# Graph layer: normalised node gather, edge messages, windowed sums, two-layer MLP

A Trainium2 kernel in Tile, and a series of changes to it. Each change is traced through the code, then its result is given.

The kernel normalises the node rows, keeps them in `h_rows` and as fp16 high and low parts in `hp`, forms relu(h[src] + edge_attr) per edge, sums by destination into `z`, and applies a two-layer MLP with a residual. Edges are handled in sets of one or two groups of up to 768. Half the columns of a paired group are gathered by GpSimd DMA into the ring `xgs`, while the others are picked on TensorE by one-hot matmuls into `pick_banks` and added into `eas` by `decode`. Each `both_units(k)` interleaves generators for VectorE work with three rounds of matmuls, and sums an earlier set's messages into 32-column windows. Tile's tracked reads and writes supply the semaphores, so the order in which the generators emit instructions decides which value a read sees.

## The inputs

The reference program's inputs, by name, type and shape:

~~~text
x: float32 [6250, 64]
src: int32 [206250]
dst: int32 [206250]
edge_attr_64: float32 [206250, 64]
L0_gnn_W1: float32 [64, 64]
L0_gnn_b1: float32 [64]
L0_gnn_W2: float32 [64, 64]
L0_gnn_b2: float32 [64]
~~~

## The kernel

This version passes the check below. Parts that the changes do not touch are left out, as marked.

~~~python
from contextlib import ExitStack
import concourse.bass as bass
import concourse.tile as tile
from concourse import mybir
from concourse.bass import ds
from concourse.masks import make_identity
from concourse._compat import with_exitstack
F32 = mybir.dt.float32
I32 = mybir.dt.int32
I16 = mybir.dt.int16
BF16 = mybir.dt.bfloat16
F16 = mybir.dt.float16
AF = mybir.ActivationFunctionType
ALU = mybir.AluOpType
AX = mybir.AxisListType
DVE = mybir.EngineType.DVE
N, E, D = 6250, 206250, 64
P = 128
G = 6
GE = P * G
NG = E // GE
TE = E - NG * GE
TP, TG = 71, 6
assert TP * TG == TE
TJ = 3
TD = TJ * P - (TE - P)
C = NG * G
CT = TJ + 1
CP = C + G
W = 32
WB = 512
R = 4
NB = N // (P * R)
TN = N - NB * P * R
EPS = 1e-5
AB = 4
RV = 2
H = 3
PP, RR = 128, 49
NP = PP * RR
assert (PP - 1) * RR < N <= NP
LASTR = N - (PP - 1) * RR
PARTS, BB = 24, 2
S = 32
J = P // S
assert PARTS * BB == RR - 1 and PP == P and PARTS % J == 0
Q = PARTS * S // P
XH = 25
CUTS = [0, 13, 25, 37, 49]
assert CUTS[-1] == RR and XH in CUTS
RAW = 3
F0 = 5
SETS = 3
RG = 2 * SETS
HEAD = 2 * RG - 1
assert (NG + 1 - F0) % HEAD == 0 and SETS == 3
GROUPS = []
for g in range(F0, NG + 1, HEAD):
    GROUPS += [(g, g + 1), (g + 2,), (g + 3, g + 4), (g + 5, g + 6), (g + 7, g + 8), (g + 9, g + 10)]
KS = len(GROUPS)
KD = KS // 2
WHOLE = [gs[0] for gs in GROUPS if len(gs) == 1]
NCH = KS // SETS
CC = SETS * 2 * H
BIAS, STEP, AMONG = 4096, 512, 1024
QW = Q // 2
PLACED = [0, 2, 6, 22, 38, NCH]
RING, AHEAD, EAS = 11, 9, 4
UP, FINE = 2.0 ** 12, 2.0 ** 11
ONE_LESS = 1 - 2.0 ** -24
NUDGE, ODD = 0.12 * 2.0 ** -12, 0.35 * 2.0 ** -12
CHECKS = [NG // 4, NG // 2, 3 * NG // 4, NG - 12]
READY = [min(NG, -(-E * P * R * (c + 1) // (N * GE)) + 1) for c in range(NB)]
# ... lines 74 to 88 left out
):
    nc = tc.nc
    ctx.enter_context(tc.manual_schedule())
    const = ctx.enter_context(tc.tile_pool(name="const", bufs=1))
    work = ctx.enter_context(tc.tile_pool(name="work", bufs=2))
    rank = ctx.enter_context(tc.tile_pool(name="rank", bufs=2))
    dram = ctx.enter_context(tc.tile_pool(name="dram", bufs=1, space=bass.MemoryType.DRAM))
    psum = ctx.enter_context(tc.tile_pool(name="psum", bufs=2, space=bass.MemoryType.PSUM))
    src_sb = const.tile([P, CP], I32, name="src_sb")
    dst_sb = const.tile([P, CP], I32, name="dst_sb")
    FIRST = (F0 + HEAD) * G
    nc.sync.dma_start(out=src_sb[:, :FIRST], in_=src_main[:, :FIRST])
    ln_stack = ExitStack()
    lnp = ln_stack.enter_context(tc.tile_pool(name="ln", bufs=2))
    assert (PP - 1) * RR + XH <= N
    xs = [lnp.tile([PP, n, D], F32, name=f"x{i}", bufs=1) for i, n in enumerate((XH, RR - XH))]
    def x_rows(r, n):
        i = r // XH
        return xs[i][:, r - i * XH:r - i * XH + n]
    eps_sb = const.tile([P, 1], F32, name="eps_sb")
    nc.vector.memset(eps_sb, EPS)
    def x_load(eng, p0, p1, r0, r1, n0):
        i = r0 // XH
        eng.dma_start(out=xs[i][p0:p1, r0 - i * XH:r1 - i * XH].rearrange("p r d -> p (r d)"),
                      in_=bass.AP(tensor=x.tensor, offset=x.offset + n0 * D,
                                  ap=[[RR * D, p1 - p0], [1, (r1 - r0) * D]]))
# ... lines 115 to 122 left out
    warm = const.tile([P, 1], F32, name="warm")
    nc.scalar.activation(warm, eps_sb, AF.Sqrt)
    def tail_load(t_sb, tail):
        flat = tail.rearrange("p j -> (p j)")
        nc.sync.dma_start(out=t_sb[:, CP - CT:CP - 1], in_=flat[:TJ * P].rearrange("(p j) -> p j", j=TJ))
        nc.sync.dma_start(out=t_sb[:, CP - 1:], in_=flat[TE - P:].rearrange("(p j) -> p j", j=1))
    nc.vector.memset(src_sb[:, C:CP - CT], 0.0)
    nc.vector.memset(dst_sb[:, C:CP - CT], 0.0)
    w1_sb = const.tile([P, D], F32, name="w1_sb")
    w2_sb = const.tile([P, D], F32, name="w2_sb")
    b1_sb = const.tile([P, 1], F32, name="b1_sb")
    b2_sb = const.tile([P, D], F32, name="b2_sb")
    ident = lnp.tile([P, P], F32, name="ident", bufs=1)
    make_identity(nc, ident)
    slots = const.tile([P, W], F32, name="slots")
    nc.gpsimd.iota(slots, pattern=[[1, W]], base=1, channel_multiplier=0,
                   allow_small_or_imprecise_dtypes=True)
    ones = const.tile([P, P], F32, name="ones")
    nc.vector.memset(ones, 1.0)
    from0 = const.tile([P, S, H], F16, name="from0")
    nc.gpsimd.iota(from0, pattern=[[1, S], [0, H]], base=AMONG, channel_multiplier=0, allow_small_or_imprecise_dtypes=True)
    ident_b = const.tile([P, P], BF16, name="ident_b")
    nc.vector.tensor_copy(ident_b, ident)
    from_b = const.tile([P, PARTS, H], F16, name="from_b")
    nc.gpsimd.iota(from_b, pattern=[[1, PARTS], [0, H]], base=BIAS // STEP, channel_multiplier=0,
                   allow_small_or_imprecise_dtypes=True)
    ident_h = const.tile([P, P], F16, name="ident_h")
    nc.vector.tensor_copy(ident_h, ident)
    ones_b = const.tile([P, P], F16, name="ones_b")
    nc.vector.memset(ones_b, 1.0)
    ahead_h = const.tile([P, P], F16, name="ahead_h")
    nc.vector.tensor_scalar_mul(ahead_h, ident, float(AMONG))
    upper = const.tile([P, P], F16, name="upper")
    nc.gpsimd.affine_select(out=upper, in_=ones_b, compare_op=ALU.is_gt, fill=0.0, base=0,
                            pattern=[[1, P]], channel_multiplier=-1)
    ids = const.tile([P, Q], F32, name="ids")
    for j in range(J):
        nc.gpsimd.iota(ids[j * S:(j + 1) * S], pattern=[[STEP * J, Q]], base=BIAS + STEP * j + AMONG,
                       channel_multiplier=1, allow_small_or_imprecise_dtypes=True)
    quarter = const.tile([P, 1], F32, name="quarter")
    for j in range(J):
        nc.vector.memset(quarter[j * S:(j + 1) * S], float(j))
    nodes_of = const.tile([P, BB + 1], F32, name="nodes_of")
    nc.gpsimd.iota(nodes_of, pattern=[[PP, BB + 1]], base=1, channel_multiplier=1, allow_small_or_imprecise_dtypes=True)
    hp = const.tile([PP, RR, 2, D], F16, name="hp")
    h_rows = dram.tile([NP, D], F32, name="h_rows")
    z = const.tile([P, N + W], F32, name="z")
    zero = const.tile([P, 1], F32, name="zero")
    nc.vector.memset(zero, 0.0)
    nc.vector.memset(z[:D, N:], 0.0)
    eas = [const.tile([P, 2, G, D], F32, name=f"ea{i}") for i in range(EAS)]
    xgs = [const.tile([P, 2, H, D], F32, name=f"xg{i}") for i in range(RING)]
    RAWS = (F0 + 1) // 2
    set_of = {g: (k, i) for k, gs in enumerate(GROUPS) for i, g in enumerate(gs)}
    set_of.update((g, (g // 2 - RAWS, g % 2)) for g in range(F0))
    def ring(ts, g):
        k, i = set_of[g]
        return ts[(k + RAWS) % len(ts)][:, i]
    raws = {}
    def rows_of(g):
        if g >= F0:
            return ring(xgs, g)
        if g not in raws:
            raws[g] = lnp.tile([P, G, D], F32, name="xr", bufs=F0)
        return raws[g]
    def attr_load(ea, g):
        if g < NG:
            nc.sync.dma_start(out=ea.rearrange("p j d -> p (j d)"),
                              in_=edge_attr[g * GE:(g + 1) * GE, :].rearrange("(p j) d -> p (j d)", j=G))
        else:
            nc.sync.dma_start(out=ea[:, G - CT:G - 1].rearrange("p j d -> p (j d)"),
                              in_=edge_attr[C * P:(C + TJ) * P, :].rearrange("(p j) d -> p (j d)", j=TJ))
            nc.sync.dma_start(out=ea[:, G - 1, :], in_=edge_attr[E - P:, :])
    beats, paces = [], []
    beat = mybir.DependencyInfo(mybir.DependencyClass.Sync, mybir.DependencyReason.ANTI)
    def gather(xg, idx, n, rows, behind=()):
        for j in range(n):
            it = nc.gpsimd.indirect_dma_start(
                out=xg[:, j, :], out_offset=None, in_=rows[:, :],
                in_offset=bass.IndirectOffsetOnAxis(ap=idx[:, j:j + 1], axis=0))
            if j >= n - len(behind):
                tc.add_manual_dep(it.ins, behind[j - n + len(behind)].ins.name, beat, reason="pace")
    def first_col(g):
        return 0 if g < NG else G - CT
    def pool_cols(g):
        return G if g < F0 else 0 if g in WHOLE else G - H
    def fetch(g, behind=()):
        lo, hi = first_col(g), pool_cols(g)
        if hi:
            gather(rows_of(g)[:, lo:], src_sb[:, g * G + lo:g * G + hi], hi - lo, x if g < RAW else h_rows, behind[lo:])
    def load(g, behind=()):
        attr_load(ring(eas, g), g)
        fetch(g, behind)
    def attr_set(k):
        gs = GROUPS[k]
        if len(gs) == 2 and gs[1] < NG:
            g = gs[0]
            nc.sync.dma_start(out=eas[(k + RAWS) % EAS].rearrange("p g j d -> p g (j d)"),
                              in_=edge_attr[g * GE:(g + 2) * GE, :].rearrange("(g p j) d -> p g (j d)", g=2, j=G))
        else:
            for g in gs:
                attr_load(ring(eas, g), g)
    pending = [(g, j) for k in range(AHEAD, KS) for g in GROUPS[k] for j in range(first_col(g), pool_cols(g))]
    assert all(5 * (set_of[g][0] - RING + 1) <= n for n, (g, j) in enumerate(pending))
    def fetch_next(behind):
        if pending:
            g, j = pending.pop(0)
            gather(rows_of(g)[:, j:], src_sb[:, g * G + j:], 1, h_rows, [behind])
    for g in range(RAW):
        load(g)
    tail_load(dst_sb, dst_tail)
    tail_load(src_sb, src_tail)
    part = const.tile([P, NCH, CC], F16, name="part")
    node = const.tile([P, NCH, CC], F16, name="node")
    assert PARTS <= S
    assert 3 * CC * max(to - c for c, to in zip(PLACED, PLACED[1:])) <= 2 * WB
    def in_all(t, n):
        return t[:, :n].unsqueeze(1).to_broadcast([P, RG, n, H])
    def over(t, n):
        return t.rearrange("p (g j) -> p g j", j=H).unsqueeze(2).to_broadcast([P, RG, n, H])
    def stretches(t_sb, c0, c1):
        g0 = F0 + c0 // 2 * HEAD
        t = t_sb[:, g0 * G:(g0 + (c1 - c0) // 2 * HEAD) * G].rearrange("p (e g j) -> p e g j", g=HEAD, j=G)
        return ((t[:, :, :2, G - H:], 0, slice(0, 2)),
                (t[:, :, 2:3].rearrange("p e o (g j) -> p e (o g) j", j=H), 0, slice(2, 4)),
                (t[:, :, 3:RG - 1, G - H:], 0, slice(4, RG)),
                (t[:, :, RG - 1:, G - H:], 1, slice(0, RG)))
    def places(c0, c1):
        n = c1 - c0
        held = [work.tile([P, WB], F32, name="ow").bitcast(I16) for _ in range(2)]
        def at(i):
            return held[i // 3][:, i % 3 * n * CC:][:, :n * CC].rearrange("p (c s) -> p c s", s=CC)
        own, off, row, second, third = at(0), at(1), at(3), at(4), at(5).bitcast(F16)
        for src, w, gs in stretches(src_sb, c0, c1):
            nc.vector.tensor_copy(own.rearrange("p c s -> p (c s)")
                                  .rearrange("p (e w g j) -> p e w g j", w=2, g=RG, j=H)[:, :, w, gs], src)
            yield
        nc.vector.tensor_scalar(row, own, 1.0 / RR, 0.5 / RR + 0.5, op0=ALU.mult, op1=ALU.add)
        yield
        nc.vector.scalar_tensor_tensor(off, row, float(-RR), own, op0=ALU.mult, op1=ALU.add)
        yield
        it = nc.vector.tensor_scalar(second, off, 1.0 / PARTS, (RR + 0.5) / PARTS - 0.5, op0=ALU.mult, op1=ALU.add)
        if c0 == 2:
            paces.append(it)
        yield
        nc.vector.scalar_tensor_tensor(node[:, c0:c1], second, float(PP), row, op0=ALU.mult, op1=ALU.add)
        yield
        nc.vector.tensor_scalar(third, second, float(BB), quarter[:, 0:1], op0=ALU.is_equal, op1=ALU.mult)
        yield
        nc.vector.scalar_tensor_tensor(off, second, float(-PARTS), off, op0=ALU.mult, op1=ALU.add)
        yield
        it = nc.vector.scalar_tensor_tensor(part[:, c0:c1], off, float(RR + BIAS // STEP), third, op0=ALU.add, op1=ALU.add)
        if c0 == 2:
            paces.append(it)
    spot_rows = dram.tile([NCH * CC, P], BF16, name="spot_rows")
    made = {}
    ats, marks, holds, ranks, spot_i = {}, {}, {}, {}, {}
    def rank_at(c):
        ats[c] = rank.tile([P, RG, PARTS, H], F16, name="at")
        nc.vector.tensor_tensor(ats[c], over(part[:, c], PARTS), in_all(from_b, PARTS), ALU.is_equal)
    def rank_count(c):
        ps = psum.tile([P, RG, PARTS, H], F32, name="rows", bufs=1)
        at = ats[c]
        nc.tensor.matmul(ps, upper, at, start=True, stop=False)
        nc.tensor.matmul(ps, ahead_h, at, start=False, stop=False)
        for d in range(1, H):
            last = nc.tensor.matmul(ps[:, :, :, d:], ones_b, at[:, :, :, :H - d], start=False, stop=(d == H - 1))
        if c < 3:
            beats.append(last)
        made[c] = ps
    def rank_of(c):
        ranks[c] = rank.tile([P, CC], F16, name="rank_of")
        with nc.allow_low_precision("a rank and AMONG make a whole number below 2048"):
            nc.vector.tensor_reduce(ranks[c].rearrange("p (g j) -> p g j", j=H),
                                    made.pop(c).rearrange("p g m j -> p g j m"), AX.X, ALU.max)
        yield
        spot_i[c] = rank.tile([P, CC], I16, name="spot_i")
        it = nc.vector.scalar_tensor_tensor(spot_i[c], part[:, c], float(STEP), ranks[c], op0=ALU.mult, op1=ALU.add)
        if c == 0:
            paces.append(it)
    mark_rows = [const.tile([P, RG, S, H], F16, name=f"marks{i}") for i in range(2)]
    for t in mark_rows:
        nc.vector.memset(t, 0.0)
    def rank_marks(c):
        marks[c] = mark_rows[c % 2]
        nc.vector.tensor_tensor(marks[c][:, :, :PARTS], ats.pop(c), over(node[:, c], PARTS), ALU.mult)
    def rank_holds(c):
        holds[c] = rank.tile([P, RG, S, H], F16, name="holds", bufs=1)
        it = nc.vector.tensor_tensor(holds[c], over(ranks[c], S), in_all(from0, S), ALU.is_equal)
        if c == 0:
            paces.append(it)
    def rank_fits(c):
        rk = ranks.pop(c).rearrange("p (g j) -> p g j", j=H)
        pieces = ((0, 2, G - H), (2, 4, 0), (4, RG, G - H)) if c % 2 == 0 else ((0, RG, G - H),)
        for u, to, c0 in pieces:
            g = GROUPS[c * SETS + u // 2][0]
            if c0:
                mine = slot[:, g * G:(g + to - u) * G].rearrange("p (g j) -> p g j", j=G)[:, :, c0:]
            else:
                mine = slot[:, g * G:(g + 1) * G].rearrange("p (g j) -> p g j", j=H)
            nc.vector.scalar_tensor_tensor(mine, rk[:, u:to], float(AMONG + S), mine, op0=ALU.is_lt, op1=ALU.mult)
            yield
    def rank_turn(c):
        turned = psum.tile([CC, P], BF16, name="rows", bufs=1)
        nc.tensor.transpose(turned, spot_i.pop(c).bitcast(BF16), ident_b)
        made[c] = turned
    def rank_turned(c):
        turned = made.pop(c)
        sp = rank.tile([CC, P], BF16, name="sp")
        nc.scalar.copy(sp, turned)
        nc.sync.dma_start(out=spot_rows[c * CC:(c + 1) * CC, :], in_=sp)
    lines = {}
    def source(c):
        n = RG // 2
        ps = psum.tile([n * S, 2, n * S], F32, name="rows", bufs=1)
        mk, oh = marks.pop(c), holds.pop(c)
        for u in range(2):
            for t in range(H):
                row = lambda a: a[:, u * n:(u + 1) * n, :, t].rearrange("p g s -> p (g s)")
                last = nc.tensor.matmul(ps[:, u], row(mk), row(oh), start=(t == 0), stop=(t == H - 1))
        if c < 2:
            beats.append(last)
        made[c] = ps
    def sourced(c):
        ps, n = made.pop(c), RG // 2
        col = rank.tile([PARTS, RG * S], I16, name="source")
# ... lines 349 to 352 left out
        if not odd:
            lines[e] = dram.tile([SETS, PARTS, 4 * S], I16, name="source_row", bufs=3)
# ... lines 355 to 359 left out
    half_banks = [psum.tile([P, 512], F32, name=f"half{i}", bufs=1) for i in range(3)]
    pick_banks = [psum.tile([P, 2, 512], F32, name=f"pick{i}", bufs=1) for i in range(2)]
# ... lines 362 to 364 left out
    def next_turn():
        turns_made[0] += 1
        return turns[turns_made[0] % 4]
    def ln_head(r, n):
        xv = x_rows(r, n)
        s = lnp.tile([PP, n], F32, name="ln_s")
        nc.vector.tensor_reduce(s, xv, AX.X, ALU.add)
        nc.vector.tensor_scalar_mul(s, s, 1.0 / D)
        nc.vector.tensor_tensor(xv, xv, s.unsqueeze(2).to_broadcast([PP, n, D]), ALU.subtract)
        sq = lnp.tile([PP, n, D], F32, name="ln_sq")
        nc.scalar.activation(sq, xv, AF.Square)
        return r, n, sq
    def ln_var(r, n, sq):
        v = lnp.tile([PP, n], F32, name="ln_v")
        nc.vector.tensor_reduce(v, sq, AX.X, ALU.add)
        nc.scalar.activation(v, v, AF.Sqrt, bias=eps_sb[:PP], scale=1.0 / D)
        return r, n, v
    def ln_rows(r, n, v):
        h = x_rows(r, n)
        nc.vector.reciprocal(v, v)
        nc.vector.tensor_scalar_mul(v, v, UP)
        nc.vector.scalar_tensor_tensor(h, h, 0.0, v.unsqueeze(2).to_broadcast([PP, n, D]),
                                       op0=ALU.max, op1=ALU.mult)
        nc.sync.dma_start(
            out=h_rows.rearrange("(p r) d -> p r d", r=RR)[:, r:r + n].rearrange("p r d -> p (r d)"),
            in_=h.rearrange("p r d -> p (r d)"),
        )
        return r, n, h
    turned_rows = []
    def ln_turn(r, m, h):
        for i in range(0, m, 4):
            n = min(4, m - i)
            pt = next_turn()[:D].rearrange("d (u p) -> d u p", u=4)
            for u in range(n):
                nc.tensor.transpose(pt[:, u, :], h[:, i + u, :], ident[:PP, :PP])
            turned_rows.append((pt, r + i, n))
    def ln_turned():
        zv = z[:D, :NP].rearrange("d (p r) -> d p r", r=RR)
        for pt, r, n in turned_rows:
            nc.scalar.activation(zv[:, :, r:r + n], pt[:, :n].rearrange("d u p -> d p u"), AF.Copy, scale=1.0 / UP)
        turned_rows.clear()
    def ln_parts(r, m, h):
        hi, lo = hp[:, r:r + m, 0], hp[:, r:r + m, 1]
        rest = lnp.tile([PP, m, D], F32, name="rest")
        sign = lnp.tile([PP, m, D], F16, name="sign")
        nc.scalar.copy(hi, h)
        nc.scalar.mul(rest, h, FINE)
        yield
        nc.vector.scalar_tensor_tensor(rest, hi, -FINE, rest, op0=ALU.mult, op1=ALU.add)
        nc.vector.scalar_tensor_tensor(lo, hi, NUDGE, rest, op0=ALU.mult, op1=ALU.add)
        yield
        nc.vector.tensor_tensor(rest, lo, rest, ALU.subtract)
        nc.vector.scalar_tensor_tensor(sign, hi, ODD, rest, op0=ALU.mult, op1=ALU.is_lt)
        yield
        nc.vector.tensor_scalar(sign, sign, -2.0, 1.0, op0=ALU.mult, op1=ALU.add)
        nc.vector.tensor_tensor(hp[:, r:r + m], hp[:, r:r + m], sign.unsqueeze(2).to_broadcast([PP, m, 2, D]), ALU.mult)
    def add_attr(y, xg, ea):
        nc.vector.scalar_tensor_tensor(y, xg, 1.0 / UP, ea, op0=ALU.mult, op1=ALU.add)
    def combine(xg, ea, n):
        add_attr(xg[:, :n], xg[:, :n], ea[:, :n])
        nc.scalar.activation(ea[:, :n], xg[:, :n], AF.Relu)
        return ea
    left = const.tile([P, CP], I16, name="left")
    flag = const.tile([1, 1], I32, name="flag")
    most = const.tile([P, len(CHECKS)], F32, name="most")
    def find_left(i):
        lo = CHECKS[i - 1] * G if i else 0
        hi = CHECKS[i] * G if i + 1 < len(CHECKS) else CP
        lf, sl = left[:, lo:hi], slot[:, lo:hi]
        nc.vector.tensor_scalar(lf, sl, 1.0, None, op0=ALU.is_lt)
        yield
        nc.vector.scalar_tensor_tensor(lf, sl, float(W), lf, op0=ALU.is_gt, op1=ALU.add)
        yield
        nc.vector.scalar_tensor_tensor(lf, dst_sb[:, lo:hi], 1.0, lf, op0=ALU.add, op1=ALU.mult)
        if hi == CP:
            nc.vector.memset(left[:TD, CP - 1:], 0.0)
        yield
# ... lines 442 to 445 left out
        done = const.tile([1, NG + 1], F32, name="done")
# ... lines 447 to 453 left out
        late = const.tile([1, 1], F32, name="late")
        nc.vector.tensor_reduce(late, done, AX.X, ALU.max)
        nc.vector.tensor_reduce(most[:, :1], most, AX.X, ALU.max)
        pf = psum.tile([P, R * D], F32, name="rows", bufs=1)
# ... lines 458 to 460 left out
    def starts_for(g):
        if 0 <= g <= NG and g not in starts:
            g -= g % RV
            n = min(RV, NG + 1 - g)
            _, vals = nc.values_load_multi_w_load_instructions(
                dst_sb[0:1, g * G:(g + n - 1) * G + 1:G], engines=(DVE,), min_val=0, max_val=N - 1,
                skip_runtime_bounds_check_because="dst holds numbers of nodes")
            for k, v in enumerate(vals):
                starts[g + k] = v
    backs, sources, spots, found, picked, halves = {}, {}, {}, {}, {}, [0]
    def source_load(d):
        sources[d] = rank.tile([P, PARTS * 4 * S], I16, name="sources", bufs=1)
        nc.sync.dma_start(out=sources[d], in_=lines[d // SETS][d % SETS].rearrange("(o m) s -> o (m s)", o=1)
                          .to_broadcast([P, PARTS * 4 * S]))
    def spot_load(d):
        spots[d] = rank.tile([P, 4 * H * P], BF16, name="spots", bufs=1)
        nc.sync.dma_start(out=spots[d], in_=spot_rows[d * 4 * H:(d + 1) * 4 * H, :]
                          .rearrange("(o t) s -> o (t s)", o=1).to_broadcast([P, 4 * H * P]))
    beyond = const.tile([P, 1], F32, name="beyond")
    nc.vector.tensor_scalar_mul(beyond, nodes_of[:, BB:], -1.0)
    def find_begin(d):
        found[d] = hot.tile([P, PARTS * BB + J, 4, S], F16, name="found")
        far = found[d][:, BB * PARTS:].rearrange("p m u s -> p (m u s)")
        nc.scalar.activation(far, sources[d][:, :J * 4 * S], AF.Abs, bias=beyond)
        return far
    def find_beyond(far):
        nc.scalar.activation(far, far, AF.Relu, bias=ones[:, 0:1], scale=-1.0)
    def find(d):
        for b in range(BB):
            for m in (0, PARTS // 2):
                nc.vector.tensor_scalar(
                    found[d][:, b * PARTS + m:b * PARTS + m + PARTS // 2].rearrange("p m u s -> p (m u s)"),
                    sources[d][:, m * 4 * S:(m + PARTS // 2) * 4 * S], nodes_of[:, b:b + 1], None, op0=ALU.is_equal)
                yield
        sources.pop(d)
    def back(d):
        backs[d] = hot.tile([P, QW, 2, 4 * H, P], F16, name="backs")
        for q in range(QW):
            for w in range(2):
                nc.vector.tensor_scalar(backs[d][:, q, w].rearrange("p t s -> p (t s)"), spots[d].bitcast(I16),
                                        ids[:, w * QW + q:w * QW + q + 1], None, op0=ALU.is_equal)
                yield
        spots.pop(d)
    across, turned = {}, {}
    def next_half():
        halves[0] += 1
        return half_banks[halves[0] % 3]
    def across_of(d, q):
        ps = next_half()
        if q == 0:
            nc.tensor.matmul(ps, hp[:, RR - 1].rearrange("p t d -> p (t d)"),
                             found[d][:, BB * PARTS:].rearrange("p m u s -> p (m u s)"), start=True, stop=False)
        for j in range(J):
            m = q * J + j
            for b in range(BB):
                last = nc.tensor.matmul(ps[:, j * P:(j + 1) * P], hp[:, b * PARTS + m].rearrange("p t d -> p (t d)"),
                                        found[d][:, b * PARTS + m].rearrange("p u s -> p (u s)"),
                                        start=(b == 0 and q > 0), stop=(b == BB - 1 and (q > 0 or j == J - 1)))
        beats.append(last)
        across[d, q] = hot.tile([P, 4, J, S], F16, name="across", bufs=3)
        nc.scalar.copy(across[d, q].rearrange("p u j s -> p j u s"), ps.rearrange("p (j u s) -> p j u s", j=J, u=4))
    def turn_of(d, q):
        ps, ac = next_half(), across.pop((d, q))
        for u in range(4):
            last = nc.tensor.matmul(ps[:, u * P:(u + 1) * P], ac[:, u].rearrange("p j s -> p (j s)"), ident_h,
                                    start=True, stop=True)
        turned[d, q] = ps
        return last
    def turn_out(d, q):
        if q == 0:
            picked[d] = hot.tile([P, Q, 4, 2 * D], F16, name="picked")
        nc.scalar.copy(picked[d][:, q].rearrange("p u d -> p (u d)"), turned.pop((d, q)))
    def pick(k, i, t):
        d, u = k // 2, k % 2 * 2 + i
        ps = pick_banks[k % 2][:, i, :2 * H * D].rearrange("p (w t d) -> p w t d", w=2, t=H)
        for q in range(Q):
            it = nc.tensor.matmul(ps[:, :, t], backs[d][:, q % QW, q // QW, u * H + t, :],
                                  picked[d][:, q, u].rearrange("p (w d) -> p w d", w=2), start=(q == 0), stop=(q == Q - 1))
            if (u * H + t) % 2 == q // QW and q % QW == QW - 1 and (u * H + t) % (2 * H) < 2 * H - 1:
                fetch_next(it)
    def norm_edges(xg):
        s = work.tile([P, G], F32, name="raw_s")
        nc.vector.tensor_reduce(s, xg, AX.X, ALU.add)
        nc.vector.tensor_scalar_mul(s, s, 1.0 / D)
        it = nc.vector.tensor_tensor(xg, xg, s.unsqueeze(2).to_broadcast([P, G, D]), ALU.subtract)
        paces.append(it)
        sq = lnp.tile([P, G, D], F32, name="raw_sq")
        nc.scalar.activation(sq, xg, AF.Square)
        fill()
        v = work.tile([P, G], F32, name="raw_v")
        paces.append(nc.vector.tensor_reduce(v, sq, AX.X, ALU.add))
        nc.scalar.activation(v, v, AF.Sqrt, bias=eps_sb, scale=1.0 / D)
        fill()
        nc.vector.reciprocal(v, v)
        it = nc.vector.scalar_tensor_tensor(xg, xg, 0.0, v.unsqueeze(2).to_broadcast([P, G, D]),
                                       op0=ALU.max, op1=ALU.mult)
        paces.append(it)
    aggs, hots, msgs = {}, {}, {}
    def sum_into_z(g):
        at = starts[g]
        nc.vector.tensor_tensor(z[:, ds(at, W)], z[:, ds(at, W)], aggs.pop(g), ALU.add)
    def one_hot(gs):
        n = len(gs) * G
        g = gs[0]
        oh = work.tile([P, 2 * G, W], F32, name="oh", bufs=2)
        mine = slots if g < F0 else slots_in[set_of[g][0] % 2]
        it = nc.vector.tensor_tensor(
            oh[:, :n], slot[:, g * G:g * G + n].unsqueeze(2).to_broadcast([P, n, W]),
            mine.unsqueeze(1).to_broadcast([P, n, W]), ALU.is_equal)
        if g < F0:
            paces.append(it)
        for i, g in enumerate(gs):
            hots[g] = oh[:, i * G:(i + 1) * G]
    def first_messages(g):
        ea, xg = ring(eas, g), rows_of(g)
        if g < RAW:
            norm_edges(xg)
            nc.vector.tensor_tensor(ea, ea, xg, ALU.add)
        else:
            add_attr(ea, xg, ea)
        nc.scalar.activation(ea, ea, AF.Relu)
        msgs[g] = ea
    def decode(k):
        ps = pick_banks[k % 2][:, :, :2 * H * D].rearrange("p i (w s) -> p i w s", w=2)
        n = len(GROUPS[k])
        ea, xg = eas[(k + RAWS) % EAS][:, :n], xgs[(k + RAWS) % RING]
        h = ps[:, :, 0]
        both = work.tile([P, 2, H * D], F32, name="both", bufs=1)
        nc.scalar.mul(both, ps[:, :, 1], 1.0 / FINE)
        yield
        nc.vector.tensor_tensor(both, h, both, ALU.add)
        yield
        nc.vector.scalar_tensor_tensor(h, both, -ONE_LESS, both, op0=ALU.mult, op1=ALU.max)
        yield
        to = ea[:, :, G - H:].rearrange("p g j d -> p g (j d)") if n == 2 else ea[:, 0].rearrange("p (i j) d -> p i (j d)", i=2)
        nc.vector.scalar_tensor_tensor(to, h, 1.0 / UP, to, op0=ALU.mult, op1=ALU.add)
        yield
        if n == 2:
            nc.vector.scalar_tensor_tensor(ea[:, :, :G - H].rearrange("p g j d -> p g (j d)"), xg.rearrange("p g j d -> p g (j d)"),
                                           1.0 / UP, ea[:, :, :G - H].rearrange("p g j d -> p g (j d)"), op0=ALU.mult, op1=ALU.add)
            yield
    def messages(k):
        gs = GROUPS[k]
        msg = eas[(k + RAWS) % EAS][:, :len(gs)]
        nc.scalar.activation(msg, msg, AF.Relu)
        for i, g in enumerate(gs):
            msgs[g] = msg[:, i]
    def window_of(g):
        k, i = set_of[g]
        if k < -1:
            return pick_banks[1][:, i, 3 * P + (k + RAWS) * W:][:, :W]
        return pick_banks[k % 2][:, i, 3 * P:][:, :W]
    def window_sum(g):
        lo, oh, msg, pa = first_col(g), hots.pop(g), msgs.pop(g), window_of(g)
        for j in range(lo, G):
            i = (j - lo) % 2
            last = nc.tensor.matmul(pa[i * D:(i + 1) * D], msg[:, j, :], oh[:, j, :], start=(j < lo + 2), stop=(j >= G - 2))
        aggs[g] = pa
        return last
    xbs = {}
    def old_rows(c):
        n0 = c * P * R
        p, r = (P, R) if c < NB else (TN, 1)
        xb = work.tile([P, R, D], F32, name="xb")
        nc.sync.dma_start(out=xb[:p, :r].rearrange("p r d -> p (r d)"),
                          in_=x[n0:n0 + p * r, :].rearrange("(p r) d -> p (r d)", r=r))
        return xb
    def parts_of(c):
        if c < NB:
            return (slice(0, D), 0, P // 2, R), (slice(D, P), P // 2, P // 2, R)
        return ((slice(0, D), 0, TN, 1),)
    def hidden(c):
        p1 = psum.tile([P, P // 2 * R], F32, name="rows", bufs=1)
        xb = xbs.pop(c) if c in xbs else old_rows(c)
        h1 = work.tile([P, R, P // 2], F32, name="h1").rearrange("f r p -> f (r p)")
        for at, p0, p, r in parts_of(c):
            n0 = c * P * R + p0 * r
            nc.tensor.matmul(p1[at, :p * r], w1_sb, z[:, n0:n0 + p * r], start=True, stop=True)
        rows = slice(0, at.stop)
        nc.scalar.activation(h1[rows, :p * r].rearrange("d (r p) -> d r p", r=r),
                             p1[rows, :p * r].rearrange("d (p r) -> d r p", r=r), AF.Relu, bias=b1_sb[rows])
        return h1, xb
    def result(c, h1, xb, bank=None):
        p2 = psum.tile([P, R * D], F32, name="rows", bufs=1) if bank is None else bank[:, :R * D]
        for at, p0, p, r in parts_of(c):
            for k in range(r):
                nc.tensor.matmul(p2[p0:p0 + p, k * D:(k + 1) * D], h1[at, k * p:(k + 1) * p], w2_sb[at],
                                 start=True, stop=True)
        p = p0 + p
        o = work.tile([P, R, D], F32, name="o")
        nc.scalar.copy(o[:p, :r].rearrange("p r d -> p (r d)"), p2[:p, :r * D])
        return o, xb
    def base_rows(c, xb):
        p, r = (P, R) if c < NB else (TN, 1)
        nc.vector.tensor_tensor(xb[:p, :r], xb[:p, :r], b2_sb[:p].unsqueeze(1).to_broadcast([p, r, D]), ALU.add)
    def store(c, o, xb, queue=nc.sync):
        n0 = c * P * R
        p, r = (P, R) if c < NB else (TN, 1)
        nc.vector.tensor_tensor(o[:p, :r], o[:p, :r], xb[:p, :r], ALU.add)
        queue.dma_start(out=out[n0:n0 + p * r, :].rearrange("(p r) d -> p (r d)", r=r),
                        in_=o[:p, :r].rearrange("p r d -> p (r d)"))
    hid, res = {}, {}
    def blocks_behind(gs):
        for c in sorted(hid):
            res[c] = result(c, *hid.pop(c))
        for c in range(NB):
            if READY[c] in gs:
                hid[c] = hidden(c)
    def blocks_out():
        for c in sorted(res):
            if c not in ready:
                ready.add(c)
            else:
                base_rows(c, res[c][1])
                store(c, *res.pop(c))
    ready = set()
    def groups_of(k):
        if k >= 0:
            return GROUPS[k]
        return [g for g in range(F0) if set_of[g][0] == k]
    def chunk(i, then):
        if i % (2 * SETS) == 0 and 0 <= i // (2 * SETS) < NCH:
            then(i // (2 * SETS))
    def is_set(k):
        return 0 <= k < KS
    searches = []
    def sums(k):
        for g in groups_of(k):
            last = window_sum(g)
        beats.append(last)
    def adds(k):
        for g in groups_of(k):
            sum_into_z(g)
            yield
    def weave(*steps):
        steps = [step for step in steps if step is not None]
        while steps:
            steps = [step for step in steps if next(step, True) is None]
    def counting(k, *steps):
        for step in steps:
            c, r = divmod(k + COUNTED[step], SETS)
            if r == 0 and 0 <= c < NCH:
                weave(step(c))
    def counted_by_columns(k):
        for step in (rank_of, rank_at, rank_marks, rank_holds, rank_fits):
            c, r = divmod(k + COUNTED[step], SETS)
            if r == 0 and 0 <= c < NCH:
                yield from step(c) or (None,)
    COUNTED = {rank_at: 13, rank_count: 11, rank_of: 10, rank_turn: 9,
               rank_turned: 9, rank_marks: 9, rank_holds: 9, rank_fits: 9, source: 8, sourced: 8}
    def searching(u):
        for c, to in zip(PLACED[2:], PLACED[3:]):
            if u == max(0, 2 * RG * (c // 2) - 60):
                searches.append(places(c, to))
        if searches and next(searches[0], True):
            searches.pop(0)
    def across_at(a):
        if a < KD * Q:
            across_of(*divmod(a, Q))
    def turn_at(a):
        if a < KD * Q:
            turn_of(*divmod(a, Q))
            turn_out(*divmod(a, Q))
    def other_steps(k):
        if k:
            one_hot(GROUPS[k - 1])
            yield
        if k > 1:
            yield from adds(k - 3)
        for g in groups_of(k - 2):
            starts_for(g)
        searching(2 * k)
        yield
        blocks_out()
        yield
        searching(2 * k + 1)
    def compares(k):
        d, odd = divmod(k, 2)
        if not odd and d + 2 < KD:
            yield from find(d + 2)
        if odd and d + 1 < KD:
            yield from back(d + 1)
    behind = []
    def both_units(k):
        d, odd = divmod(k, 2)
        far = find_begin(d + 2) if not odd and d + 2 < KD else None
        decoded, compared, others = decode(k - 1) if k else iter(()), compares(k), other_steps(k)
        next(decoded, None)
        for _ in range(3):
            next(compared, None)
        for _ in range(3):
            next(decoded, None)
            next(compared, None)
            next(others, None)
        if not odd and d + 3 < KD:
            source_load(d + 3)
        if odd and d + 2 < KD:
            spot_load(d + 2)
        weave(decoded, compared, counted_by_columns(k), others)
        behind.extend(groups_of(k - 4))
        for s in range(3):
            turn_at(3 * k + 6 + s)
            across_at(3 * k + 8 + s)
            if s == 0:
                counting(k, source, rank_turn)
                if k > 1:
                    messages(k - 2)
            if s == 1:
                counting(k, sourced, rank_turned)
                if k % SETS == 2:
                    blocks_behind(behind)
                    behind.clear()
            if s == 2:
                if far is not None:
                    find_beyond(far)
                counting(k, rank_count)
                if k % SETS == 0:
                    blocks_behind(behind)
                    behind.clear()
                if k:
                    sums(k - 2)
                if is_set(k + EAS - 2):
                    attr_set(k + EAS - 2)
            for t in range(2):
                pick(k, *divmod(2 * s + t, H))
        for g in GROUPS[k]:
            if g in CHECKS:
                searches.append(find_left(CHECKS.index(g)))
    def fill():
        while split:
            if next(split[0], True) is None:
                return
            split.pop(0)
    slot = const.tile([P, CP], I16, name="slot")
    base = const.tile([1, NG + 1], F32, name="base")
    def bases():
        nc.vector.tensor_copy(dst_sb[0:1, C:C + 1], dst_sb[0:1, CP - CT:CP - CT + 1])
        nc.vector.tensor_copy(base, dst_sb[0:1, 0:C + 1:G])
        pb = psum.tile([P, P * R], F32, name="rows", bufs=1)
        nc.tensor.matmul(pb[:, :NG + 1], ones[0:1, :], base, start=True, stop=True)
        return pb
    def slots_of_edges(pb):
        it = nc.vector.scalar_tensor_tensor(
            slot[:, :C].rearrange("p (g j) -> p g j", j=G),
            dst_sb[:, :C].rearrange("p (g j) -> p g j", j=G), 1.0,
# ... lines 806 to 898 left out
    hot = ctx.enter_context(tc.tile_pool(name="hot", bufs=2))
# ... lines 900 to 909 left out
    far = find_begin(1)
    weave(find(1))
    find_beyond(far)
    turn_at(Q - 1)
    across_at(Q)
    across_at(Q + 1)
    source_load(2)
    for to in slots_in:
        nc.vector.tensor_copy(to, slots)
    weave(adds(-3))
    weave(adds(-2))
    for k in range(KS):
        both_units(k)
    assert not searches and not pending
    any_left = nc.values_load(flag[0:1, 0:1], min_val=0, max_val=P * N)
    xbs[NB] = old_rows(NB)
    decoded, summed = decode(KS - 1), adds(KS - 3)
    messages(KS - 2)
    one_hot(GROUPS[KS - 1])
    weave(decoded, summed)
    messages(KS - 1)
    for k in (KS - 2, KS - 1):
        for g in groups_of(k):
            starts_for(g)
    sums(KS - 2)
    weave(adds(KS - 2))
    sums(KS - 1)
    for g in range(KS - 4, KS - 1):
        behind.extend(groups_of(g))
    blocks_behind(behind)
    for c in sorted(res):
        base_rows(c, res[c][1])
        store(c, *res.pop(c))
    weave(adds(KS - 1))
    ends = dict(hid)
    for c in range(NB):
        if READY[c] in groups_of(KS - 1):
            ends[c] = hidden(c)
    ends[NB] = hidden(NB)
# ... lines 949 to 954 left out
    def all_windows(msg, lf, n):
        for w in range(0, N, WB):
            wn = min(WB, N - w)
            lw = work.tile([P, G], F32, name="lw")
            nc.vector.tensor_scalar(lw[:, :n], lf, float(w), None, op0=ALU.subtract)
            pw = psum.tile([D, WB], F32, name="rows", bufs=1)
            for j in range(n):
                ow = work.tile([P, WB], F32, name="ow")
# ... lines 963 to 965 left out
    wide = hot.tile([P, PARTS * BB + J, 4, S], F16, name="found").rearrange("p m u s -> p (m u s)").bitcast(F32)[:, :WB]
    with tc.If(any_left > 0):
        nc.gpsimd.iota(wide, pattern=[[1, WB]], base=1, channel_multiplier=0, allow_small_or_imprecise_dtypes=True)
        with tc.For_i(0, NG, 1) as i:
            idx = work.tile([P, G], I32, name="idx")
            lf = work.tile([P, G], F32, name="lf")
# ... lines 972 to 988 left out
_OUTS = [((N, D), 'float32')]
def kernel(x, src, dst, edge_attr_64, L0_gnn_W1, L0_gnn_b1, L0_gnn_W2, L0_gnn_b2):
# ... lines 991 to 995 left out
    def groups(a):
        a = _np.asarray(a)
        main = a[:NG * GE].reshape(NG, P, G).transpose(1, 0, 2).reshape(P, NG * G)
        return main, a[NG * GE:].reshape(TP, TG)
# ... lines 1000 to 1007 left out
    for name, a in ins.items():
        a = _np.ascontiguousarray(a)
        arrays[f"in_{name}_dram"] = a
        args.append(nc.dram_tensor(f"in_{name}_dram", a.shape, _mybir.dt.from_np(a.dtype), kind="ExternalInput").ap())
    for i, (shape, dtype) in enumerate(_OUTS):
        dt = _mybir.dt.from_np(_np.dtype(dtype))
        args.append(nc.dram_tensor(f"out_{i}_dram", shape, dt, kind="ExternalOutput").ap())
# ... lines 1015 to 1020 left out
~~~

## The check

Each version is built for the chip and then run in the instruction-level simulator with its race detector on. The run must end, and the outputs must be finite and agree with the reference within bounds. A version can fail by a data race (a PSUM bank conflict among them), a semaphore race, a deadlock, NaN or inf, wrong values, a read of memory that it has not written, or a refusal by the build. The simulator fills memory that was never written with NaN and refuses most reads of bytes that still belong to an earlier tile. Tile gives a tile its slot at its first write; tiles of one tag take their slots in the order in which the code first writes them, while other ready work may be reordered; a deadlock over slots is found when the kernel is built.

## Change 1, to the kernel above

~~~diff
--- before.py
+++ after.py
@@ -67,7 +67,7 @@
 PLACED = [0, 2, 6, 22, 38, NCH]
 RING, AHEAD, EAS = 11, 9, 4
 UP, FINE = 2.0 ** 12, 2.0 ** 11
-ONE_LESS = 1 - 2.0 ** -24
+HALF_LAST = 2.0 ** -24 * (1 + 2.0 ** -9)
 NUDGE, ODD = 0.12 * 2.0 ** -12, 0.35 * 2.0 ** -12
 CHECKS = [NG // 4, NG // 2, 3 * NG // 4, NG - 12]
 READY = [min(NG, -(-E * P * R * (c + 1) // (N * GE)) + 1) for c in range(NB)]
@@ -152,6 +152,11 @@
     nc.vector.memset(ones_b, 1.0)
     ahead_h = const.tile([P, P], F16, name="ahead_h")
     nc.vector.tensor_scalar_mul(ahead_h, ident, float(AMONG))
+    weigh_high = const.tile([P, P], F16, name="weigh_high")
+    weigh_sign = const.tile([P, P], F16, name="weigh_sign")
+    weigh_last = const.tile([P, P], F16, name="weigh_last")
+    for t, by in ((weigh_high, FINE), (weigh_sign, 2 * FINE), (weigh_last, -FINE * HALF_LAST)):
+        nc.vector.tensor_scalar_mul(t, ident, by)
     upper = const.tile([P, P], F16, name="upper")
     nc.gpsimd.affine_select(out=upper, in_=ones_b, compare_op=ALU.is_gt, fill=0.0, base=0,
                             pattern=[[1, P]], channel_multiplier=-1)
@@ -417,7 +422,7 @@
         nc.vector.scalar_tensor_tensor(sign, hi, ODD, rest, op0=ALU.mult, op1=ALU.is_lt)
         yield
         nc.vector.tensor_scalar(sign, sign, -2.0, 1.0, op0=ALU.mult, op1=ALU.add)
-        nc.vector.tensor_tensor(hp[:, r:r + m], hp[:, r:r + m], sign.unsqueeze(2).to_broadcast([PP, m, 2, D]), ALU.mult)
+        nc.vector.tensor_tensor(hi, hi, sign, ALU.mult)
     def add_attr(y, xg, ea):
         nc.vector.scalar_tensor_tensor(y, xg, 1.0 / UP, ea, op0=ALU.mult, op1=ALU.add)
     def combine(xg, ea, n):
@@ -580,20 +585,27 @@
             add_attr(ea, xg, ea)
         nc.scalar.activation(ea, ea, AF.Relu)
         msgs[g] = ea
+    fetched = {}
+    def picks_of(k):
+        return pick_banks[k % 2][:, :, :2 * H * D].rearrange("p i (w s) -> p i w s", w=2)
+    def decode_parts(k, i):
+        if i == 0:
+            fetched[k] = (work.tile([P, 2, 2, H * D], F16, name="both", bufs=2),
+                          work.tile([P, 2, H * D], F16, name="minus", bufs=2))
+        both, minus = fetched[k]
+        nc.scalar.copy(both[:, i], picks_of(k)[:, i])
+        nc.scalar.activation(minus[:, i], both[:, i, 0], AF.Relu, scale=-1.0)
+    def decode_sum(k, i):
+        both, minus = fetched[k]
+        terms = (weigh_high, both[:, i, 0]), (weigh_sign, minus[:, i]), (ident_h, both[:, i, 1]), (weigh_last, minus[:, i])
+        for j, (weights, rows) in enumerate(terms):
+            nc.tensor.matmul(picks_of(k)[:, i, 0], weights, rows, start=(j == 0), stop=(j == len(terms) - 1))
     def decode(k):
-        ps = pick_banks[k % 2][:, :, :2 * H * D].rearrange("p i (w s) -> p i w s", w=2)
         n = len(GROUPS[k])
         ea, xg = eas[(k + RAWS) % EAS][:, :n], xgs[(k + RAWS) % RING]
-        h = ps[:, :, 0]
-        both = work.tile([P, 2, H * D], F32, name="both", bufs=1)
-        nc.scalar.mul(both, ps[:, :, 1], 1.0 / FINE)
-        yield
-        nc.vector.tensor_tensor(both, h, both, ALU.add)
-        yield
-        nc.vector.scalar_tensor_tensor(h, both, -ONE_LESS, both, op0=ALU.mult, op1=ALU.max)
-        yield
+        h = picks_of(k)[:, :, 0]
         to = ea[:, :, G - H:].rearrange("p g j d -> p g (j d)") if n == 2 else ea[:, 0].rearrange("p (i j) d -> p i (j d)", i=2)
-        nc.vector.scalar_tensor_tensor(to, h, 1.0 / UP, to, op0=ALU.mult, op1=ALU.add)
+        nc.vector.scalar_tensor_tensor(to, h, 1.0 / (UP * FINE), to, op0=ALU.mult, op1=ALU.add)
         yield
         if n == 2:
             nc.vector.scalar_tensor_tensor(ea[:, :, :G - H].rearrange("p g j d -> p g (j d)"), xg.rearrange("p g j d -> p g (j d)"),
@@ -721,12 +733,14 @@
         if a < KD * Q:
             turn_of(*divmod(a, Q))
             turn_out(*divmod(a, Q))
-    def other_steps(k):
+    def banked_steps(k):
         if k:
+            yield from decode(k - 1)
             one_hot(GROUPS[k - 1])
             yield
         if k > 1:
             yield from adds(k - 3)
+    def other_steps(k):
         for g in groups_of(k - 2):
             starts_for(g)
         searching(2 * k)
@@ -744,28 +758,31 @@
     def both_units(k):
         d, odd = divmod(k, 2)
         far = find_begin(d + 2) if not odd and d + 2 < KD else None
-        decoded, compared, others = decode(k - 1) if k else iter(()), compares(k), other_steps(k)
-        next(decoded, None)
+        compared, others = compares(k), other_steps(k)
         for _ in range(3):
-            next(compared, None)
-        for _ in range(3):
-            next(decoded, None)
             next(compared, None)
             next(others, None)
         if not odd and d + 3 < KD:
             source_load(d + 3)
         if odd and d + 2 < KD:
             spot_load(d + 2)
-        weave(decoded, compared, counted_by_columns(k), others)
+        weave(compared, counted_by_columns(k), others)
         behind.extend(groups_of(k - 4))
         for s in range(3):
+            if s == 0 and k:
+                decode_sum(k - 1, 0)
             turn_at(3 * k + 6 + s)
+            if s == 0 and k:
+                decode_parts(k - 1, 1)
             across_at(3 * k + 8 + s)
             if s == 0:
                 counting(k, source, rank_turn)
                 if k > 1:
                     messages(k - 2)
             if s == 1:
+                if k:
+                    decode_sum(k - 1, 1)
+                weave(banked_steps(k))
                 counting(k, sourced, rank_turned)
                 if k % SETS == 2:
                     blocks_behind(behind)
@@ -781,6 +798,7 @@
                     sums(k - 2)
                 if is_set(k + EAS - 2):
                     attr_set(k + EAS - 2)
+                decode_parts(k, 0)
             for t in range(2):
                 pick(k, *divmod(2 * s + t, H))
         for g in GROUPS[k]:
@@ -923,6 +941,9 @@
     assert not searches and not pending
     any_left = nc.values_load(flag[0:1, 0:1], min_val=0, max_val=P * N)
     xbs[NB] = old_rows(NB)
+    decode_sum(KS - 1, 0)
+    decode_parts(KS - 1, 1)
+    decode_sum(KS - 1, 1)
     decoded, summed = decode(KS - 1), adds(KS - 3)
     messages(KS - 2)
     one_hot(GROUPS[KS - 1])
~~~

The change has ScalarE copy picked rows out of `pick_banks` and TensorE rebuild them with four weighted matmuls, and leaves `lo` unsigned. Two things are to be checked: whether each `decode_sum` overwrites only picks already copied by `decode_parts` and leaves the bank's window sums intact, and whether its four terms give the value the old `max` gave for either sign of `hi`.

`decode_parts(k, 0)` stands in unit k under `s == 2`, while the last pick of half 0, `pick(k, 0, 2)`, was issued under `s == 1`. `decode_parts(k - 1, 1)` runs in the next unit, after all six picks. Each `decode_sum` reads the `both` and `minus` rows its `decode_parts` wrote, so it waits for that copy. It writes columns 0:192 of its bank, and `window_of` uses columns 384:416. The Trainium skill's PSUM page states that a starting matmul clears written bits, not data. The window there is set k - 3's, closed by `sums(k - 3)` one unit earlier; set k - 2 uses the other tile. `adds(k - 3)` reads intact sums. The later `decode(k - 1)` still comes before any gather into its `xgs` slot: set k + 10, the next owner, is reached in unit k only by the fifth gather, which is issued under `s == 2`.

Let m be |hi|, moved exactly by one-hot matmuls. For positive `hi`, `minus` is 0 and the sum is 2048m + lo. For negative `hi` it is -2048m + 4096m + lo - 2^-13(1 + 2^-9)m. The old `max`, times 2048, gave 2048m + lo and (2048m + lo)(1 - 2^-24). For a normal fp16 `hi` the negative cases differ, before rounding, by less than 2^-32 of the value, and all four weights are exact in fp16.

Verdict: it passes the check.

Result: the version passed the check.

## Change 2, to the kernel above

~~~diff
--- before.py
+++ after.py
@@ -52,11 +52,18 @@
 F0 = 5
 SETS = 3
 RG = 2 * SETS
-HEAD = 2 * RG - 1
-assert (NG + 1 - F0) % HEAD == 0 and SETS == 3
-GROUPS = []
-for g in range(F0, NG + 1, HEAD):
-    GROUPS += [(g, g + 1), (g + 2,), (g + 3, g + 4), (g + 5, g + 6), (g + 7, g + 8), (g + 9, g + 10)]
+HEAD, PAIR = 2 * RG - 1, 4 * RG - 3
+SINGLES, DOUBLES = 3, 11
+assert F0 + SINGLES * HEAD + DOUBLES * PAIR == NG + 1 and SETS == 3
+GROUPS, RATES = [], []
+g = F0
+for h in range(SINGLES + 2 * DOUBLES):
+    last = h >= SINGLES and (h - SINGLES) % 2
+    GROUPS += [(g, g + 1), (g + 2,), (g + 3, g + 4)]
+    g += 5
+    GROUPS += [(g, g + 1), (g + 2,), (g + 3, g + 4)] if last else [(g, g + 1), (g + 2, g + 3), (g + 4, g + 5)]
+    g += 5 if last else 6
+    RATES += [4 if last else 5] * 2 * SETS
 KS = len(GROUPS)
 KD = KS // 2
 WHOLE = [gs[0] for gs in GROUPS if len(gs) == 1]
@@ -223,9 +230,13 @@
             for g in gs:
                 attr_load(ring(eas, g), g)
     pending = [(g, j) for k in range(AHEAD, KS) for g in GROUPS[k] for j in range(first_col(g), pool_cols(g))]
-    assert all(5 * (set_of[g][0] - RING + 1) <= n for n, (g, j) in enumerate(pending))
-    def fetch_next(behind):
-        if pending:
+    gates = [0, 0]
+    def fetch_next(k, behind):
+        rate = RATES[min(k + AHEAD, KS - 1)]
+        gates[0] += rate
+        if pending and gates[0] >= 5 * (gates[1] + 1):
+            gates[1] += 1
+            assert k < set_of[pending[0][0]][0] < k + RING
             g, j = pending.pop(0)
             gather(rows_of(g)[:, j:], src_sb[:, g * G + j:], 1, h_rows, [behind])
     for g in range(RAW):
@@ -241,21 +252,31 @@
     def over(t, n):
         return t.rearrange("p (g j) -> p g j", j=H).unsqueeze(2).to_broadcast([P, RG, n, H])
     def stretches(t_sb, c0, c1):
-        g0 = F0 + c0 // 2 * HEAD
-        t = t_sb[:, g0 * G:(g0 + (c1 - c0) // 2 * HEAD) * G].rearrange("p (e g j) -> p e g j", g=HEAD, j=G)
-        return ((t[:, :, :2, G - H:], 0, slice(0, 2)),
-                (t[:, :, 2:3].rearrange("p e o (g j) -> p e (o g) j", j=H), 0, slice(2, 4)),
-                (t[:, :, 3:RG - 1, G - H:], 0, slice(4, RG)),
-                (t[:, :, RG - 1:, G - H:], 1, slice(0, RG)))
+        wide = c0 >= 2 * SINGLES
+        n, size, chunks = ((c1 - c0) // 4, PAIR, 4) if wide else ((c1 - c0) // 2, HEAD, 2)
+        assert n * chunks == c1 - c0 and (wide or c1 <= 2 * SINGLES)
+        g0 = GROUPS[c0 * SETS][0]
+        t = t_sb[:, g0 * G:(g0 + n * size) * G].rearrange("p (e g j) -> p e g j", g=size, j=G)
+        parts = []
+        for w in range(chunks):
+            a = GROUPS[(c0 + w) * SETS][0] - g0
+            if len(GROUPS[(c0 + w) * SETS + 1]) == 1:
+                parts += [(t[:, :, a:a + 2, G - H:], w, slice(0, 2)),
+                          (t[:, :, a + 2:a + 3].rearrange("p e o (g j) -> p e (o g) j", j=H), w, slice(2, 4)),
+                          (t[:, :, a + 3:a + 5, G - H:], w, slice(4, RG))]
+            else:
+                parts += [(t[:, :, a:a + RG, G - H:], w, slice(0, RG))]
+        return chunks, parts
     def places(c0, c1):
         n = c1 - c0
         held = [work.tile([P, WB], F32, name="ow").bitcast(I16) for _ in range(2)]
         def at(i):
             return held[i // 3][:, i % 3 * n * CC:][:, :n * CC].rearrange("p (c s) -> p c s", s=CC)
         own, off, row, second, third = at(0), at(1), at(3), at(4), at(5).bitcast(F16)
-        for src, w, gs in stretches(src_sb, c0, c1):
+        chunks, parts = stretches(src_sb, c0, c1)
+        for src, w, gs in parts:
             nc.vector.tensor_copy(own.rearrange("p c s -> p (c s)")
-                                  .rearrange("p (e w g j) -> p e w g j", w=2, g=RG, j=H)[:, :, w, gs], src)
+                                  .rearrange("p (e w g j) -> p e w g j", w=chunks, g=RG, j=H)[:, :, w, gs], src)
             yield
         nc.vector.tensor_scalar(row, own, 1.0 / RR, 0.5 / RR + 0.5, op0=ALU.mult, op1=ALU.add)
         yield
@@ -313,7 +334,7 @@
             paces.append(it)
     def rank_fits(c):
         rk = ranks.pop(c).rearrange("p (g j) -> p g j", j=H)
-        pieces = ((0, 2, G - H), (2, 4, 0), (4, RG, G - H)) if c % 2 == 0 else ((0, RG, G - H),)
+        pieces = ((0, 2, G - H), (2, 4, 0), (4, RG, G - H)) if len(GROUPS[c * SETS + 1]) == 1 else ((0, RG, G - H),)
         for u, to, c0 in pieces:
             g = GROUPS[c * SETS + u // 2][0]
             if c0:
@@ -537,7 +558,7 @@
             it = nc.tensor.matmul(ps[:, :, t], backs[d][:, q % QW, q // QW, u * H + t, :],
                                   picked[d][:, q, u].rearrange("p (w d) -> p w d", w=2), start=(q == 0), stop=(q == Q - 1))
             if (u * H + t) % 2 == q // QW and q % QW == QW - 1 and (u * H + t) % (2 * H) < 2 * H - 1:
-                fetch_next(it)
+                fetch_next(k, it)
     def norm_edges(xg):
         s = work.tile([P, G], F32, name="raw_s")
         nc.vector.tensor_reduce(s, xg, AX.X, ALU.add)
~~~

The change regroups the edges with more single-group sets, paces `fetch_next` by `RATES`, and makes `stretches` copy per chunk. Two things are to be checked: whether every gather from `fetch_next` lands in its `xgs` slot after that slot's last reader and before its own `decode`, and whether `places`, stepped by `searching`, writes `part` and `node` for each chunk before `rank_at` and `rank_marks` read them.

Each unit makes five `fetch_next` calls. A call adds `RATES[min(k + AHEAD, KS - 1)]` to `gates[0]`, and one gather goes out per 5 gained, so a unit issues 5 gathers, or 4 for the `last` pattern. Six sets hold five pairs of 6 columns, 30, or four pairs, 24, so the rates match. From set 9 on, unit k gathers for sets k + 7 to k + 10. The slot's previous owner, set m - 11, is no later than k - 1; `decode(k - 1)` is traced before unit k's picks, and `decode(m)` comes in unit m + 1. The ring holds.

`places(6, 22)` enters `searches` at u = 0. There `wide` is true, and four chunks give 3 + 1 + 3 + 3 = 10 copies, each with a yield. Seven arithmetic steps follow: `node` is step 14, `part` step 17. One step per `searching` call puts step 17 at u = 16, in unit 8. `rank_at(6)` runs in unit 5, since 5 + 13 = 3 · 6, and units 0 to 5 take only twelve steps. It compares `part[:, 6]` before any instruction has written it.

Verdict: it reads memory that it has not written, or goes out of bounds.

Result: the version read memory that it had not written, or went out of bounds.

~~~text
RuntimeError: Attempt to read data for sbuf tensor part_216 (id: 50) accessed memory that's uninitialized
~~~

## Change 3, on top of change 1

~~~diff
--- before.py
+++ after.py
@@ -733,14 +733,12 @@
         if a < KD * Q:
             turn_of(*divmod(a, Q))
             turn_out(*divmod(a, Q))
-    def banked_steps(k):
+    def other_steps(k):
         if k:
-            yield from decode(k - 1)
             one_hot(GROUPS[k - 1])
             yield
         if k > 1:
             yield from adds(k - 3)
-    def other_steps(k):
         for g in groups_of(k - 2):
             starts_for(g)
         searching(2 * k)
@@ -759,9 +757,8 @@
         d, odd = divmod(k, 2)
         far = find_begin(d + 2) if not odd and d + 2 < KD else None
         compared, others = compares(k), other_steps(k)
-        for _ in range(3):
+        for _ in range(2):
             next(compared, None)
-            next(others, None)
         if not odd and d + 3 < KD:
             source_load(d + 3)
         if odd and d + 2 < KD:
@@ -782,7 +779,7 @@
             if s == 1:
                 if k:
                     decode_sum(k - 1, 1)
-                weave(banked_steps(k))
+                    weave(decode(k - 1))
                 counting(k, sourced, rank_turned)
                 if k % SETS == 2:
                     blocks_behind(behind)
~~~

The change returns `one_hot` and `adds` to `other_steps`, leaves `decode` alone in the middle step, and runs two compare steps and no other steps before the loads. Two things are to be checked: whether `source_load` and `spot_load` can get their single slots from `find` and `back`, and whether `places` writes `part[:, c]` before `rank_at(c)` reads it in the `weave`.

`find(d + 2)` makes four compares and `back(d + 1)` three pairs of compares. Two steps are emitted before the loads; the rest come in the `weave`. `sources` and `spots` have one slot each, and a new tile takes it at its first write, the DMA, once every accessor of the old tile is done. The remaining compares read rows already loaded and need nothing queued behind the held DMA, so no circle forms.

`places(6, 22)` enters `searches` at u = 0 and has four copies plus seven arithmetic steps, the eleventh writing `part`. Unit k calls `searching` for u = 2k and 2k + 1, so units 0 to 4 take ten steps, and the eleventh belongs to `searching(10)` in unit 5. There `others` is untouched before the `weave`. In round one `counted_by_columns(5)` runs the reduce of `rank_of(5)`, and `others` runs `one_hot`. In round two the same `next` finishes `rank_of(5)` and calls `rank_at(6)`, as 5 + 13 = 3 · 6, while `others` still has `adds(2)` before `searching(10)`. The compare reads `part[:, 6]` with no earlier writer.

Verdict: it reads memory that it has not written, or goes out of bounds.

Result: the version read memory that it had not written, or went out of bounds.

~~~text
RuntimeError: Attempt to read data for sbuf tensor part_222 (id: 53) accessed memory that's uninitialized
~~~

## Change 4, to the kernel above

~~~diff
--- before.py
+++ after.py
@@ -52,11 +52,18 @@
 F0 = 5
 SETS = 3
 RG = 2 * SETS
-HEAD = 2 * RG - 1
-assert (NG + 1 - F0) % HEAD == 0 and SETS == 3
-GROUPS = []
-for g in range(F0, NG + 1, HEAD):
-    GROUPS += [(g, g + 1), (g + 2,), (g + 3, g + 4), (g + 5, g + 6), (g + 7, g + 8), (g + 9, g + 10)]
+HEAD, PAIR = 2 * RG - 1, 4 * RG - 3
+SINGLES, DOUBLES = 3, 11
+assert F0 + SINGLES * HEAD + DOUBLES * PAIR == NG + 1 and SETS == 3
+GROUPS, RATES = [], []
+g = F0
+for h in range(SINGLES + 2 * DOUBLES):
+    last = h >= SINGLES and (h - SINGLES) % 2
+    GROUPS += [(g, g + 1), (g + 2,), (g + 3, g + 4)]
+    g += 5
+    GROUPS += [(g, g + 1), (g + 2,), (g + 3, g + 4)] if last else [(g, g + 1), (g + 2, g + 3), (g + 4, g + 5)]
+    g += 5 if last else 6
+    RATES += [4 if last else 5] * 2 * SETS
 KS = len(GROUPS)
 KD = KS // 2
 WHOLE = [gs[0] for gs in GROUPS if len(gs) == 1]
@@ -223,9 +230,13 @@
             for g in gs:
                 attr_load(ring(eas, g), g)
     pending = [(g, j) for k in range(AHEAD, KS) for g in GROUPS[k] for j in range(first_col(g), pool_cols(g))]
-    assert all(5 * (set_of[g][0] - RING + 1) <= n for n, (g, j) in enumerate(pending))
-    def fetch_next(behind):
-        if pending:
+    gates = [0, 0]
+    def fetch_next(k, behind):
+        rate = RATES[min(k + AHEAD, KS - 1)]
+        gates[0] += rate
+        if pending and gates[0] >= 5 * (gates[1] + 1):
+            gates[1] += 1
+            assert k < set_of[pending[0][0]][0] < k + RING
             g, j = pending.pop(0)
             gather(rows_of(g)[:, j:], src_sb[:, g * G + j:], 1, h_rows, [behind])
     for g in range(RAW):
@@ -241,21 +252,31 @@
     def over(t, n):
         return t.rearrange("p (g j) -> p g j", j=H).unsqueeze(2).to_broadcast([P, RG, n, H])
     def stretches(t_sb, c0, c1):
-        g0 = F0 + c0 // 2 * HEAD
-        t = t_sb[:, g0 * G:(g0 + (c1 - c0) // 2 * HEAD) * G].rearrange("p (e g j) -> p e g j", g=HEAD, j=G)
-        return ((t[:, :, :2, G - H:], 0, slice(0, 2)),
-                (t[:, :, 2:3].rearrange("p e o (g j) -> p e (o g) j", j=H), 0, slice(2, 4)),
-                (t[:, :, 3:RG - 1, G - H:], 0, slice(4, RG)),
-                (t[:, :, RG - 1:, G - H:], 1, slice(0, RG)))
+        wide = c0 >= 2 * SINGLES
+        n, size, chunks = ((c1 - c0) // 4, PAIR, 4) if wide else ((c1 - c0) // 2, HEAD, 2)
+        assert n * chunks == c1 - c0 and (wide or c1 <= 2 * SINGLES)
+        g0 = GROUPS[c0 * SETS][0]
+        t = t_sb[:, g0 * G:(g0 + n * size) * G].rearrange("p (e g j) -> p e g j", g=size, j=G)
+        parts = []
+        for w in range(chunks):
+            a = GROUPS[(c0 + w) * SETS][0] - g0
+            if len(GROUPS[(c0 + w) * SETS + 1]) == 1:
+                parts += [(t[:, :, a:a + 2, G - H:], w, slice(0, 2)),
+                          (t[:, :, a + 2:a + 3].rearrange("p e o (g j) -> p e (o g) j", j=H), w, slice(2, 4)),
+                          (t[:, :, a + 3:a + 5, G - H:], w, slice(4, RG))]
+            else:
+                parts += [(t[:, :, a:a + RG, G - H:], w, slice(0, RG))]
+        return chunks, parts
     def places(c0, c1):
         n = c1 - c0
         held = [work.tile([P, WB], F32, name="ow").bitcast(I16) for _ in range(2)]
         def at(i):
             return held[i // 3][:, i % 3 * n * CC:][:, :n * CC].rearrange("p (c s) -> p c s", s=CC)
         own, off, row, second, third = at(0), at(1), at(3), at(4), at(5).bitcast(F16)
-        for src, w, gs in stretches(src_sb, c0, c1):
+        chunks, parts = stretches(src_sb, c0, c1)
+        for src, w, gs in parts:
             nc.vector.tensor_copy(own.rearrange("p c s -> p (c s)")
-                                  .rearrange("p (e w g j) -> p e w g j", w=2, g=RG, j=H)[:, :, w, gs], src)
+                                  .rearrange("p (e w g j) -> p e w g j", w=chunks, g=RG, j=H)[:, :, w, gs], src)
             yield
         nc.vector.tensor_scalar(row, own, 1.0 / RR, 0.5 / RR + 0.5, op0=ALU.mult, op1=ALU.add)
         yield
@@ -313,7 +334,7 @@
             paces.append(it)
     def rank_fits(c):
         rk = ranks.pop(c).rearrange("p (g j) -> p g j", j=H)
-        pieces = ((0, 2, G - H), (2, 4, 0), (4, RG, G - H)) if c % 2 == 0 else ((0, RG, G - H),)
+        pieces = ((0, 2, G - H), (2, 4, 0), (4, RG, G - H)) if len(GROUPS[c * SETS + 1]) == 1 else ((0, RG, G - H),)
         for u, to, c0 in pieces:
             g = GROUPS[c * SETS + u // 2][0]
             if c0:
@@ -537,7 +558,7 @@
             it = nc.tensor.matmul(ps[:, :, t], backs[d][:, q % QW, q // QW, u * H + t, :],
                                   picked[d][:, q, u].rearrange("p (w d) -> p w d", w=2), start=(q == 0), stop=(q == Q - 1))
             if (u * H + t) % 2 == q // QW and q % QW == QW - 1 and (u * H + t) % (2 * H) < 2 * H - 1:
-                fetch_next(it)
+                fetch_next(k, it)
     def norm_edges(xg):
         s = work.tile([P, G], F32, name="raw_s")
         nc.vector.tensor_reduce(s, xg, AX.X, ALU.add)
@@ -712,8 +733,9 @@
         for c, to in zip(PLACED[2:], PLACED[3:]):
             if u == max(0, 2 * RG * (c // 2) - 60):
                 searches.append(places(c, to))
-        if searches and next(searches[0], True):
-            searches.pop(0)
+        for _ in range(2 if u < 2 * RG else 1):
+            if searches and next(searches[0], True):
+                searches.pop(0)
     def across_at(a):
         if a < KD * Q:
             across_of(*divmod(a, Q))
~~~

The change regroups the edges with more single-group sets, paces `fetch_next` by `RATES`, copies per chunk in `stretches`, and doubles early `searching` steps. Two things are to be checked: whether `places` finishes `part` and `node` for each chunk before `rank_at` and `rank_marks` read them, and whether every `fetch_next` gather fills its `xgs` slot after that slot's last reader and before its own `decode`.

`places(6, 22)` enters `searches` at u = 0. Its four-chunk stretches need 3 + 1 + 3 + 3 = 10 copies, then seven arithmetic steps, `node` being step 14 and `part` step 17. For u below 12 each `searching` call advances two steps, so `node` is written at u = 6 in unit 3 and `part` at u = 8 in unit 4. `rank_at(6)` runs in unit 5 and `rank_marks(6)` in unit 9. The placings of chunks 22 and 38 begin at u = 72 and 168, with 34 calls for 17 steps before units 53 and 101, which leaves 17 calls for a `find_left` in the list. The last `find_left`, queued in unit 142, has 14 calls in which to end, against 12 in the kernel.

A unit makes five `fetch_next` calls and issues 5 gathers, or 4 under the lower rate, matching 30 or 24 pool columns per six sets. Counting from set 9, unit k gathers for sets k + 7 to k + 10, inside the assertion's bounds. The slot's former set m - 11 is k - 1 or earlier, and `decode(k - 1)` is emitted before unit k's picks. `decode(m)` follows in unit m + 1, so each row is in place for it.

Verdict: it passes the check.

Result: the version passed the check.
